# A change to a kernel

A Trainium2 kernel in raw Bass. Each change is traced through the code before it is run; then its result is given, and at the end why.

## The inputs

From the reference program:

~~~python
kernel_name = 'mk_conv_seq_d2_conv_nchw512_r2_df1198'
~~~

The reference program's inputs, by name, type and shape:

~~~text
x: float32 [4, 256, 32, 32]
L0_conv_wq: float32 [256, 256]
L0_conv_wk: float32 [256, 256]
L0_conv_wv: float32 [256, 256]
L0_conv_dw_kernel: float32 [768, 1, 5, 5]
L0_conv_pw_kernel: float32 [768, 8, 1, 1]
L0_conv_proj_kernel: float32 [256, 512, 1, 1]
L0_conv_bn_gamma: float32 [256]
L0_conv_bn_beta: float32 [256]
L0_conv_bn_mean: float32 [256]
L0_conv_bn_var: float32 [256]
L1_conv_f_w: float32 [256, 256]
L1_conv_f_b: float32 [256]
L1_conv_g_w: float32 [256, 256]
L1_conv_g_b: float32 [256]
L1_conv_h_w: float32 [256, 256]
L1_conv_h_b: float32 [256]
L1_conv_o_w: float32 [256, 256]
L1_conv_o_b: float32 [256]
~~~

## The kernel

This version passes the check below. Parts that the changes do not touch are left out, as marked.

~~~python
from contextlib import ExitStack
import numpy as np
import concourse.bass as bass
from concourse import mybir
ALU = mybir.AluOpType
ACT = mybir.ActivationFunctionType
AX = mybir.AxisListType
F32 = mybir.dt.float32
F32R = mybir.dt.float32r
P = 128
B = 4
C = 256
SIDE = 32
N = SIDE * SIDE
CK = C // P
HALF = N // 2
NB = N // P
D = 8
HEADS = C // D
HPT = P // D
TILES = 3 * CK
TAPS = 5
PAD = TAPS // 2
ROW = SIDE + PAD
IMG = (SIDE + 2 * PAD) * ROW + PAD
IMG += -IMG % 4
KV0 = PAD * ROW
RB = -(-SIDE * ROW // P)
SCW = P + 1
# ... lines 30 to 34 left out
NTAPS = TAPS * TAPS
MIDDLE = NTAPS // 2
TAP_ORDER = [MIDDLE] + [i for i in range(NTAPS) if i not in (MIDDLE, MIDDLE + 1)] + [MIDDLE + 1]
DVE_TILES = (2, 3, 0, 1)
POOL_TILES = (4, 5)
# ... lines 40 to 46 stand in the diff
PE_SHARED_TAPS = 10
PE_TAPS = [(PE_TILE, i) for i in range(NTAPS)] + [(PE_SHARED_TILE, i) for i in range(PE_SHARED_TAPS)]
# ... lines 49 to 51 left out
def pool_order(taps):
    own = [(t, i) for i in range(NTAPS) for t in POOL_TILES]
# ... lines 54 to 59 stand in the diff
FIRST_POOL_SEQ = pool_order([tap for tap in ALL_TAPS if tap not in PE_TAPS])
DVE_SEQ = [(t, i) for t in DVE_TILES for i in range(NTAPS) if (t, i) not in POOL_SEQ + LATE_SEQ]
DVE_TAPS, PRODUCTS = len(DVE_SEQ), len(POOL_SEQ)
# ... lines 63 to 66 left out
FIRST_ADD_SEQ = [tap for tap in FIRST_POOL_SEQ if tap not in POOL_STARTS]
POOL_ADDS = len(ADD_SEQ)
# ... lines 69 to 74 stand in the diff
TAPS_Q_RAW = (0, 1)
TAPS_MAX = (2, 2, 2, 2, 2, 2, 0, 1, 0, 0)
TAPS_ATT = (0, 0, 4, 4, 2, 2, 3, 5, 2, 1)
LATES_PWKV = (2, 1, 0, 1, 0, 1, 0, 0)
LATES_RAWKV = (3, 0, 0, 1, 6, 4, 5, 1)
PRODUCTS_RAWKV = (0, 0, 0, 1, 0, 1, 0, 0)
PRODUCTS_PWQ = 2
PRODUCTS_RAWQ = (0, 0, 1, 1)
PRODUCTS_KVT = (0, 0, 1, 0, 0, 1, 1, 1, 2)
PRODUCTS_MB = 3
PRODUCTS_X1 = (2, 1, 2, 0)
# ... lines 86 to 91 stand in the diff
FIRST_TAPS = 65
FIRST_WEIGHTS = 24
FIRST_PRODUCTS_RAWKV = (0, 0, 0, 1, 2, 0, 0, 2)
FIRST_PRODUCTS_KVT = (0, 1, 0, 0, 0, 0, 0, 0, 0)
FIRST_PRODUCTS_RAWQ = (0, 0, 0, 2)
FIRST_PRODUCTS_CONV = (10, 7, 6)
FIRST_PRODUCTS_M = 18
A_BANKS = 4
# ... lines 100 to 105 stand in the diff
QUARTER = N // QUARTERS
KD_STEP = HEADS + HPT
E_PAIR, T_PAIR = 0, 2
STORES = 4
def conv_seq_kernel(nc, x, wqkv, dw, pw, proj, bn, fgw, hw, ow, l1b, masks, out):
    with ExitStack() as ctx:
        def sb(name, shape, dt=F32):
# ... lines 113 to 119 stand in the diff
        t_lo = sb("t_lo", [P, CK, N], F32R)
        raw = sb("raw", [P, TILES, IMG])
        conv = sb("conv", [P, TILES, N])
        rows = sb("rows", [P, ROW_BUFS, N])
        q_raw = sb("q_raw", [P, 2, CK, N])
        prod = sb("prod", [P, PROD_BUFS, N])
        pt = sb("pt", [P, PT_BUFS, NB, P])
        kt = sb("kt", [P, RB, C])
        vt = sb("vt", [P, RB, CK, SCW + 1])
        x1 = sb("x1", [P, CK, N])
        x1_t = sb("x1_t", [P, NB, C])
        ht = sb("ht", [P, NB, C])
        wqkv_hi = sb("wqkv_hi", [P, CK, TILES * P], F32R)
        wqkv_lo = sb("wqkv_lo", [P, CK, TILES * P], F32R)
        fg = sb("fg", [P, CK, C])
# ... lines 135 to 137 left out
        proj_sb = sb("proj_sb", [P, 2 * CK, C])
        dw_sb = sb("dw_sb", [P, TILES, NTAPS])
        oh_w = sb("oh_w", [P, CK, C])
# ... lines 141 to 147 stand in the diff
        kd = sb("kd", [P, CK * KD_STEP])
        mb = sb("mb", [P, 2 * CK, C])
        den = sb("den", [P, QUARTER])
        stats = sb("stats", [P, CK, 2, 6])
        mv = sb("mv", [P, CK, 2])
        row_c = sb("row_c", [P, NB])
        late = rows[:, CK, :]
        qp = rows[:, 0:CK, :]
        ident = mask_sb[:, 0:P]
# ... lines 157 to 159 left out
        raw_img = raw[:, :, 0:(SIDE + 2 * PAD) * ROW].rearrange("p t (y x) -> p t y x", x=ROW)
# ... lines 161 to 167 left out
        bn_ve, bn_scale, bn_shift, minus_half = (small[:, i, 0:CK] for i in range(4))
        neg_max, row_sum, row_rcp = (small[:, i, :] for i in (5, 6, 7))
# ... lines 170 to 175 stand in the diff
        acc = ps[:, 6:8, :].rearrange("p a n -> p (a n)").rearrange("p (y x) -> p y x", x=SIDE)
        qkv_loaded = sem("qkv_loaded")
        conv_loaded = sem("conv_loaded")
        w_loaded = sem("w_loaded")
        x_loaded = sem("x_loaded")
        res_loaded = sem("res_loaded")
        stored = sem("stored")
        weights_hi = sem("weights_hi")
        weights_lo = sem("weights_lo")
        constants_set = sem("constants_set")
# ... lines 186 to 196 left out
        hi_ready = sem("hi_ready")
        lo_ready = sem("lo_ready")
        a_full = sem("a_full")
        a_free = sem("a_free")
        d_full = sem("d_full")
        d_free = sem("d_free")
        den_ready = sem("den_ready")
        bc_part = sem("bc_part")
        conv_dve = sem("conv_dve")
# ... lines 206 to 210 left out
        rstd_ready = sem("rstd_ready")
        x1_ready = sem("x1_ready")
        x1_hi = sem("x1_hi")
# ... lines 214 to 219 stand in the diff
        max_ready = sem("max_ready")
        exp_done = sem("exp_done")
# ... lines 222 to 225 left out
        A_AT, D_AT = {}, {}
        def lay_out(table, units, b, at):
            for name, n in units:
# ... lines 229 to 236 stand in the diff
            nx = b_ + 1 < B
# ... lines 238 to 252 stand in the diff
            return len(FIRST_POOL_SEQ) + (PRODUCTS + LATE) * b - PRODUCTS + n
        def add_count(b, n):
# ... lines 255 to 259 left out
        def a_bank(slot):
            return ps[:, slot % A_BANKS, :]
        def d_bank(slot):
            return ps[:, 4 + slot % D_BANKS, :]
        def split_lo(engine, b):
# ... lines 265 to 271 stand in the diff
        def weight(t, i):
            return dw_sb[:, t, TAP_ORDER[i]:TAP_ORDER[i] + 1]
        def tap_view(t, i):
            dy, dx = shift(i)
# ... lines 276 to 282 stand in the diff
        def inner(image, i):
            dy, dx = shift(i)
            return image[:, max(0, -dy):SIDE - max(0, dy), max(0, -dx):SIDE - max(0, dx)]
        def square(image):
            return image.rearrange("p (y x) -> p y x", x=SIDE)
        def diagonal(t, i):
            n = PE_TAPS.index((t, i))
            for buffer in (conv[:, PE_SHARED_TILE, :], ht[:, 0:4, :].rearrange("p a c -> p (a c)"),
# ... lines 291 to 293 left out
                n -= N // P
        block = ctx.enter_context(nc.Block())
# ... lines 296 to 302 stand in the diff
            load_x(0)
            sp.dma_start(mask_sb[:], masks).then_inc(conv_loaded, 16)
            sp.dma_start(dw_sb[:], dw).then_inc(conv_loaded, 16)
            sp.dma_start(bn_sb[:], bn).then_inc(conv_loaded, 16)
            sp.dma_start(l1b_sb[:], l1b).then_inc(w_loaded, 16)
            sp.dma_start(fg_st, fgw).then_inc(w_loaded, 16)
            sp.dma_start(hw_st, hw).then_inc(w_loaded, 16)
# ... lines 310 to 325 stand in the diff
                    sp.wait_ge(d_free, D_AT["v", b] + (q + 1) * NB // STORES)
                    sp.dma_start(out[b][:, blocks, :], x1_t[:, blocks, :]).then_inc(stored, 16)
            sp.wait_ge(stored, 16 * STORES * B)
        @block.tensor
        def _(pe):
            def a_slot(slot):
                if slot >= A_BANKS:
                    pe.wait_ge(a_free, slot - A_BANKS + 1)
                return a_bank(slot)
            def d_slot(slot):
                if slot >= D_BANKS:
                    pe.wait_ge(d_free, slot - D_BANKS + 1)
                return d_bank(slot)
            def split_product(dst, terms, before_lo=lambda: None):
                for k, (lh, ll, rh, rl) in enumerate(terms):
                    pe.matmul(dst, lh, rh, start=(k == 0), stop=False)
                    pe.matmul(dst, ll, rh, start=False, stop=False)
                before_lo()
# ... lines 344 to 366 stand in the diff
                    for i in range(taps):
                        dst, view = square(bank), tap_view(t, i)
                        y0, y1 = h * SIDE // 2, (h + 1) * SIDE // 2
                        if i > 0:
                            dy, dx = shift(i)
                            y0, y1 = max(y0, -dy), min(y1, SIDE - dy)
# ... lines 373 to 378 left out
                    mm.then_inc(a_full, 1)
            def scores(slot, kv_done, blocks):
                pe.wait_ge(a_free, kv_done)
                dst = d_slot(slot)
                for h in range(CK):
                    for j in range(blocks):
                        mm = pe.matmul(dst[:, h * C:h * C + SCW], kt[:, j, h * P:(h + 1) * P],
                                       vt[:, j, h, 0:SCW], start=(j == 0), stop=(j == blocks - 1))
                mm.then_inc(d_full, 1)
# ... lines 388 to 393 left out
            def denominators(slot, scores_slot, q, q_done):
                pe.wait_ge(d_free, scores_slot + 1)
                pe.wait_ge(a_free, q_done)
                dst = d_slot(slot)
                for h in range(CK):
                    for g in range(QUARTERS):
                        mm = pe.matmul(dst[HEADS * g:HEADS * (g + 1), 0:QUARTER], kd[:, HEADS * h:HEADS * (h + 1)],
                                       q[:, h, g * QUARTER:(g + 1) * QUARTER], start=(h == 0), stop=(h == CK - 1))
                mm.then_inc(d_full, 1)
# ... lines 403 to 409 left out
            def spread_denominators(slot, dens, h):
# ... lines 411 to 422 left out
                mm.then_inc(d_full, 2)
            def energy(b, i):
                if i > 0:
                    pe.wait_ge(exp_done, NB * b + i)
# ... lines 427 to 434 left out
            def p_transposes(b, i):
                pe.wait_ge(exp_done, NB * b + i + 1)
# ... lines 437 to 442 stand in the diff
                                          ident)
                    mm.then_inc(t_full, 1)
            def values(b, i):
                pe.wait_ge(t_free, 16 * b + 2 * (i + 1))
                dst = d_slot(D_AT["v", b] + i)
                for j in range(NB):
                    mm = pe.matmul(dst[:, 0:C], pt[:, i % PT_BUFS, j, :], ht[:, j, :],
                                   start=(j == 0), stop=(j == NB - 1))
# ... lines 451 to 457 stand in the diff
                        mm = pe.matmul(dst[:, i * C:(i + 1) * C], x1[:, k, n], oh_w[:, k, :],
                                       start=(k == 0), stop=(k == CK - 1))
                mm.then_inc(d_full, 1)
            def body(b):
                with_next = b + 1 < B
                pe.wait_ge(conv_dve, dve_count(b, KV_TAPS))
                pe.wait_ge(conv_pool, add_count(b, POOL_ADDS))
                for j in range(A_PWKV):
                    dst = a_slot(A_AT["pwkv", b] + j)
                    for t in range(CK, TILES):
                        c0 = (t - CK) * P
                        mm = pe.matmul(dst[:, c0:c0 + P], conv[:, t, j * P:(j + 1) * P], pw_sb[:, t, :],
# ... lines 470 to 483 stand in the diff
                            pe.wait_ge(conv_pool, late_add_count(b, LATE - 1))
# ... lines 485 to 500 stand in the diff
                    dst = d_slot(D_AT["proj", b] + u)
# ... lines 502 to 505 left out
                    mm.then_inc(d_full, 1)
                if with_next:
                    score_transposes(A_AT["st_raw", b + 1], D_AT["sc_raw", b + 1])
                output_weights(b, 0)
# ... lines 510 to 517 stand in the diff
                    for i in range(2):
                        for k in range(CK):
# ... lines 520 to 556 stand in the diff
                    spread_denominators(D_AT["bc_raw", b + 1], 2 * b + 3, 0)
# ... lines 558 to 561 left out
                for i in range(2, NB):
                    if i == NB // 2:
                        pe.wait_ge(d_free, D_AT["t", b] + D_T)
# ... lines 565 to 567 left out
                p_transposes(b, NB - 1)
                values(b, NB - 2)
# ... lines 570 to 576 stand in the diff
                    mm = pe.matmul(ps[:, 4, m * C:(m + 1) * C], hw_st[:, k, m * P:(m + 1) * P], ow_st[:, k, :],
# ... lines 578 to 585 left out
            for m in range(CK):
                cols = slice(m * P, (m + 1) * P)
# ... lines 588 to 592 left out
            for m in range(CK):
                cols = slice(m * P, (m + 1) * P)
# ... lines 595 to 600 left out
            for k in range(CK):
# ... lines 602 to 609 stand in the diff
            diagonal_conv(A_AT["conv_shared", 0], PE_SHARED_TILE, PE_SHARED_TAPS)
# ... lines 611 to 618 left out
                body(b)
        @block.scalar
        def _(act):
            def split_x(b):
# ... lines 623 to 639 stand in the diff
                for n in range(first, min(last, len(seq))):
                    t, i = seq[n]
                    if (t, i) in POOL_STARTS:
                        act.wait_ge(a_free, image_drained(b, t))
                        if b:
                            act.wait_ge(a_full, conv_read(b - 1, t))
                        dst, part = conv[:, t, :], False
                    else:
                        m = adds.index((t, i))
                        if b:
                            act.wait_ge(conv_pool, add_count(b, max(m - PROD_BUFS + 1, 0)))
                        elif m >= PROD_BUFS:
                            act.wait_ge(conv_pool, m - PROD_BUFS + 1)
                        dst, part = prod[:, m % PROD_BUFS, :], True
                    product(dst, t, i, part)
            def product(dst, t, i, part):
# ... lines 656 to 658 left out
                act.activation(dst, view, ACT.Copy, scale=weight(t, i)).then_inc(prod_ready, 1)
            def late_products(b, first, last):
                for n in range(first, min(last, LATE)):
# ... lines 662 to 674 stand in the diff
            def fused_weights(slot, kind):
                act.wait_ge(a_full, slot + 1)
                act.copy(mb[:, CK * kind:CK * (kind + 1), :],
                         a_bank(slot).rearrange("p (h m) -> p h m", h=CK)).then_inc(a_free, 1)
            def diagonal_conv(slot, t):
                for h in range(A_CONV):
                    act.wait_ge(a_full, slot + h + 1)
                    act.copy(conv[:, t, h * HALF:(h + 1) * HALF], a_bank(slot + h)).then_inc(a_free, 1)
            def body(b):
                with_next = b + 1 < B
                done, late_done = [0], [0]
                def lates(n):
                    late_products(b, late_done[0], late_done[0] + n)
                    late_done[0] += n
                def products(n):
                    if with_next and n:
# ... lines 691 to 704 stand in the diff
                    u = A_AT["pwq", b] + i
                    act.wait_ge(a_full, u + 1)
                    act.activation(qp[:, t, h * HALF:(h + 1) * HALF], a_bank(u), ACT.Relu).then_inc(a_free, 1)
                score_transposes(A_AT["st_pw", b])
                products(PRODUCTS_PWQ)
# ... lines 710 to 718 stand in the diff
                mm.then_inc(res_biased, 1)
                fused_weights(A_AT["mb_pw", b], 1)
                products(PRODUCTS_MB)
                for u, (c, h) in enumerate(UNITS):
                    cols = slice(h * HALF, (h + 1) * HALF)
                    act.wait_ge(x1_ready, D_PROJ * b + u + 1)
                    act.copy(x1[:, c, cols], d_bank(D_AT["proj", b] + u))
                    act.activation(hi[:, c, cols], d_bank(D_AT["proj", b] + u), ACT.Copy).then_inc(x1_hi, 1)
# ... lines 727 to 732 left out
                for u in range(A_X1T):
                    s = A_AT["x1t", b] + u
                    act.wait_ge(a_full, s + 1)
# ... lines 736 to 747 stand in the diff
                    products(PRODUCTS_T[u])
                def exps(i):
                    act.wait_ge(max_ready, NB * b + i + 1)
# ... lines 751 to 755 left out
                def transposed(i):
                    if i >= PT_BUFS:
                        act.wait_ge(d_full, D_AT["v", b] + i - PT_BUFS + 1)
# ... lines 759 to 773 left out
            act.activation(wqkv_hi[:], wqkv_st, ACT.Copy).then_inc(weights_hi, 1)
            split_x(0)
            done = [0]
            def products(n):
                conv_products(0, done[0], done[0] + n)
# ... lines 779 to 791 stand in the diff
            products(FIRST_PRODUCTS_CONV[1])
# ... lines 793 to 802 left out
        def _(dve):
            steps = [0]
            def step(op):
                op.then_inc(dve_step, 1)
                steps[0] += 1
                dve.wait_ge(dve_step, steps[0])
# ... lines 809 to 842 left out
            def scores(slot):
                dve.wait_ge(d_full, slot + 1)
                src = d_bank(slot).rearrange("p (h c) -> p h c", h=CK)
                dve.tensor_tensor(s_masked[:], src[:, :, 0:P], mask_blk.unsqueeze(1).to_broadcast([P, CK, P]), ALU.mult)
                heads = kd.rearrange("p (h g) -> p h g", g=KD_STEP)[:, :, 0:HPT]
                dve.tensor_tensor(heads, mask_head.unsqueeze(1).to_broadcast([P, CK, HPT]),
                                  src[:, :, P:P + 1].to_broadcast([P, CK, HPT]), ALU.mult).then_inc(d_free, 1)
            def denominators(slot):
                dve.wait_ge(d_full, slot + 1)
                dve.tensor_scalar(den[:], d_bank(slot)[:, 0:QUARTER], ATT_EPS, None, ALU.add).then_inc(d_free, 1)
                dve.wait_ge(d_free, slot + 1)
                dve.reciprocal(den[:], den[:]).then_inc(den_ready, 1)
            def scaled_queries(slot, q, t):
                for h in range(2):
                    u = 2 * t + h
                    cols = slice(h * HALF, (h + 1) * HALF)
                    dve.wait_ge(d_full, slot + u + 1)
                    dve.tensor_tensor(q[:, t, cols], q[:, t, cols], d_bank(slot + u), ALU.mult).then_inc(d_free, 1)
            def body(b):
                with_next = b + 1 < B
                done = [0]
                def taps(n):
                    if with_next:
                        last = min(done[0] + n, DVE_TAPS - CARRY)
                        conv_taps(b + 1, done[0], last)
                        done[0] = last
# ... lines 869 to 880 left out
                for u, (c, h) in enumerate(UNITS):
                    cols = slice(h * HALF, (h + 1) * HALF)
                    bank = d_bank(D_AT["proj", b] + u)
                    dve.wait_ge(d_full, D_AT["proj", b] + u + 1)
                    dve.scalar_tensor_tensor(bank, bank, bn_scale[:, c:c + 1], x1[:, c, cols],
                                             ALU.mult, ALU.add).then_inc(x1_ready, 1)
                    taps(TAPS_PROJ[2 * u])
                    dve.wait_ge(x1_hi, D_PROJ * b + u + 1)
                    op = dve.bn_stats(stats[:, c, h, :], x1[:, c, cols])
                    if h == 1:
                        step(op)
                        step(dve.bn_aggr(mv[:, c, :], stats[:, c, :, :]))
                        dve.tensor_scalar(stat_ve[:, c:c + 1], mv[:, c, 1:2], NORM_EPS, None,
                                          ALU.add).then_inc(var_ready, 1)
# ... lines 895 to 911 stand in the diff
                for k in range(CK):
# ... lines 913 to 929 stand in the diff
                    dve.scalar_tensor_tensor(t_lo[:, c, cols], d_bank(D_AT["t", b] + u),
# ... lines 931 to 939 stand in the diff
                        dve.tensor_reduce(neg_max[:, i:i + 1], ps[:, E_PAIR:E_PAIR + 2, :].rearrange("p a n -> p (a n)"),
                                          AX.X, ALU.max, negate=True).then_inc(row_max, 1)
                        dve.wait_ge(row_max, NB * b + i + 1)
                        dve.tensor_scalar(neg_max[:, i:i + 1], neg_max[:, i:i + 1], row_c[:, i:i + 1],
                                          row_c[:, i:i + 1], ALU.subtract, ALU.add).then_inc(max_ready, 1)
# ... lines 945 to 948 left out
                    if 1 <= i <= NB:
                        dve.wait_ge(exp_done, NB * b + i)
# ... lines 951 to 991 left out
        def _(pool):
# ... lines 993 to 996 left out
            def add(total, m, i):
# ... lines 998 to 1036 left out
def kernel(x, L0_conv_wq, L0_conv_wk, L0_conv_wv, L0_conv_dw_kernel, L0_conv_pw_kernel, L0_conv_proj_kernel,
# ... lines 1038 to 1042 left out
    kind, head, d = np.meshgrid(np.arange(3), np.arange(HEADS), np.arange(D), indexing="ij")
# ... lines 1044 to 1077 left out
~~~

## The check

Each version is built for the chip and then run in the instruction-level simulator with its race detector on. The run must end, and the outputs must be finite and agree with the reference within bounds. A version can fail by a data race, a semaphore race, a deadlock, NaN or inf, wrong values, a read of memory that it has not written, or a refusal by the build. The simulator fills memory that was never written with NaN and refuses most reads of bytes that still belong to an earlier tile.

## Change 1, to the kernel above

~~~diff
--- before.py
+++ after.py
@@ -40,7 +40,7 @@
 SHARED_TILE = 1
 LATE = 10
 SHARED_TAPS = 7
-PROD_BUFS = 3
+PROD_BUFS = 5
 KV_TILES = (2, 4, 5, 3)
 Q_TILES = (0, 1)
 PE_TILE, PE_SHARED_TILE = 5, 0
@@ -54,6 +54,7 @@
     for i in range(SHARED_TAPS):
         own.insert(SHARED_AT + 2 * i, (SHARED_TILE, LATE + i))
     return [tap for tap in own if tap in taps]
+SPLIT_TILES = (SHARED_TILE,)
 LATE_SEQ = [(SHARED_TILE, i) for i in range(LATE)]
 ALL_TAPS = [(t, i) for t in range(TILES) for i in range(NTAPS)]
 POOL_SEQ = pool_order(ALL_TAPS)
@@ -69,6 +70,7 @@
 TAPS_SCORES_PW, TAPS_DEN_PW, TAPS_SCORES_RAW, TAPS_DEN_RAW = 10, 4, 1, 0
 TAPS_Q_PW = (2, 3)
 TAPS_PROJ = (0, 1, 0, 0, 0, 0, 1, 2)
+TAPS_STAT = 0
 TAPS_HT = (0, 2, 0, 2)
 TAPS_FOLD = (1, 0)
 TAPS_T = (0, 2, 0, 1)
@@ -86,6 +88,7 @@
 PRODUCTS_X1T = (0, 2, 1, 0)
 PRODUCTS_FOLD = 1
 PRODUCTS_T = (1, 2, 0, 3)
+ROWS_AT = (3, 3, 2, 0)
 PRODUCTS_EXP = (2, 3, 4, 1, 1, 2, 1, 0, 0, 1)
 PRODUCTS_ATT = (1, 2, 2, 1, 1, 4, 3, 5, 0, 3)
 RSTD_AT = (15, 15)
@@ -100,6 +103,9 @@
 D_BANKS = 2
 A_RAWKV, A_RAWQ, A_KVT, A_PWQ, A_PWKV, A_X1T = 2 * len(KV_TILES), 2 * len(Q_TILES), RB, 2 * CK, NB, NB // 2
 A_CONV = 2
+A_TB = 2
+MIX = "qkkqkkqkkqkkk"
+DEN_AT = 3
 D_BC, D_PROJ, D_T, D_HT = 2 * CK, 2 * CK, 2 * CK, NB // 2
 UNITS = [(0, 0), (1, 0), (0, 1), (1, 1)]
 QUARTERS = 4
@@ -113,7 +119,6 @@
             return ctx.enter_context(nc.sbuf_tensor(name, shape, dt))
         def sem(name):
             return ctx.enter_context(nc.semaphore(name))
-        x_in = sb("x_in", [P, CK, N])
         hi = sb("hi", [P, CK, N], F32R)
         lo = sb("lo", [P, CK, N], F32R)
         t_hi = sb("t_hi", [P, CK, N], F32R)
@@ -141,7 +146,7 @@
         mask_sb = sb("mask_sb", [P, 2 * P + HPT + CK * P])
         bn_sb = sb("bn_sb", [P, 4, CK])
         l1b_sb = sb("l1b_sb", [P, 4, CK])
-        small = sb("small", [P, 16, 8])
+        small = sb("small", [P, 18, 8])
         oh_b = sb("oh_b", [P, C])
         s_masked = sb("s_masked", [P, CK, P])
         s_t = sb("s_t", [P, CK, P])
@@ -170,6 +175,7 @@
         u_b, row_v, row_c0 = small[:, 11, 0:CK], small[:, 11, CK:2 * CK], small[:, 11, 2 * CK:2 * CK + 1]
         rstd_mean, rstd_v, rstd_mean_v, t_b = (small[:, i, 0:CK] for i in range(12, 16))
         ones = small[:, 4, 0:1]
+        mean_terms, row_terms = small[:, 16, 0:CK + 1], small[:, 17, 0:NB]
         stat_ve, stat_rstd = (small[:, i, 0:CK] for i in (8, 9))
         bn_tmp = small[:, 10, 0:CK]
         ps = ctx.enter_context(nc.psum_tensor("ps", [P, 8, 512], F32))
@@ -214,6 +220,8 @@
         stat_products = sem("stat_products")
         fold_ready = sem("fold_ready")
         fold_hi_ready = sem("fold_hi_ready")
+        t_bias_ready = sem("t_bias_ready")
+        row_consts = sem("row_consts")
         t_hi_ready = sem("t_hi_ready")
         e_full = sem("e_full")
         row_max = sem("row_max")
@@ -229,8 +237,15 @@
                 table[name, b] = at
                 at += n
             return at
+        def lay_out_mixed(b, at):
+            A_RQ[b] = [at + i for i, kind in enumerate(MIX) if kind == "q"]
+            A_KT[b] = [at + i for i, kind in enumerate(MIX) if kind == "k"]
+            return at + len(MIX)
+        A_RQ, A_KT = {}, {}
         a_end = lay_out(A_AT, [("raw_kv", A_RAWKV), ("kvt", A_KVT), ("raw_q", A_RAWQ), ("conv", A_CONV),
                                ("conv_shared", A_CONV), ("st_raw", 1), ("mb_raw", 1)], 0, 0)
+        A_KT[0] = [A_AT["kvt", 0] + j for j in range(A_KVT)]
+        A_RQ[0] = [A_AT["raw_q", 0] + u for u in range(A_RAWQ)]
         d_end = lay_out(D_AT, [("sc_raw", 1), ("den_raw", 1), ("bc_raw", D_BC)], 0, 0)
         A_FIRST, D_FIRST = a_end, d_end
         for b_ in range(B):
@@ -238,15 +253,21 @@
             a_end = lay_out(A_AT, [("pwkv", A_PWKV)], b_, a_end)
             a_end = lay_out(A_AT, [("raw_kv", A_RAWKV * nx)], b_ + 1, a_end)
             a_end = lay_out(A_AT, [("pwq", A_PWQ), ("st_pw", 1)], b_, a_end)
-            a_end = lay_out(A_AT, [("raw_q", A_RAWQ * nx), ("kvt", A_KVT * nx)], b_ + 1, a_end)
+            if nx:
+                a_end = lay_out_mixed(b_ + 1, a_end)
             a_end = lay_out(A_AT, [("mb_pw", 1)], b_, a_end)
             a_end = lay_out(A_AT, [("st_raw", nx), ("mb_raw", nx)], b_ + 1, a_end)
-            a_end = lay_out(A_AT, [("x1t", A_X1T)], b_, a_end)
+            a_end = lay_out(A_AT, [("x1t", A_X1T), ("tb", A_TB), ("row", 1)], b_, a_end)
+            assert A_AT["row", b_] % A_BANKS >= T_PAIR
             d_end = lay_out(D_AT, [("sc_pw", 1), ("den_pw", 1), ("bc_pw", D_BC)], b_, d_end)
             d_end = lay_out(D_AT, [("sc_raw", nx)], b_ + 1, d_end)
-            d_end = lay_out(D_AT, [("proj", D_PROJ), ("ht", D_HT), ("fold", 1), ("row", 1), ("t", D_T)], b_, d_end)
-            d_end = lay_out(D_AT, [("den_raw", nx), ("bc_raw", D_BC * nx)], b_ + 1, d_end)
+            d_end = lay_out(D_AT, [("proj", D_PROJ), ("ht", D_HT // 2), ("fold", 1), ("ht2", D_HT // 2)], b_, d_end)
+            d_end = lay_out(D_AT, [("den_raw", nx)], b_ + 1, d_end)
+            d_end = lay_out(D_AT, [("t", D_T)], b_, d_end)
+            d_end = lay_out(D_AT, [("bc_raw", D_BC * nx)], b_ + 1, d_end)
             d_end = lay_out(D_AT, [("v", NB)], b_, d_end)
+        def ht_slot(b, u):
+            return D_AT["ht", b] + u if u < D_HT // 2 else D_AT["ht2", b] + u - D_HT // 2
         def dve_count(b, n):
             return DVE_TAPS * b + n
         def product_count(b, n):
@@ -265,7 +286,7 @@
             for h in range(2):
                 engine.wait_ge(hi_ready, 2 * b + h + 1)
                 cols = slice(h * HALF, (h + 1) * HALF)
-                engine.tensor_tensor(lo[:, :, cols], x_in[:, :, cols], hi[:, :, cols].bitcast(F32),
+                engine.tensor_tensor(lo[:, :, cols], q_raw[:, b % 2, :, cols], hi[:, :, cols].bitcast(F32),
                                      ALU.subtract).then_inc(lo_ready, 1)
         def shift(i):
             return TAP_ORDER[i] // TAPS - PAD, TAP_ORDER[i] % TAPS - PAD
@@ -276,7 +297,7 @@
             o = (PAD + dy) * ROW + PAD + dx
             return raw[:, t, o:o + SIDE * ROW].rearrange("p (y x) -> p y x", x=ROW)[:, :, 0:SIDE]
         def image_drained(b, t):
-            return (A_AT["raw_q", b] + 2 * (Q_TILES.index(t) + 1) if t in Q_TILES
+            return (A_RQ[b][2 * Q_TILES.index(t) + 1] + 1 if t in Q_TILES
                     else A_AT["raw_kv", b] + 2 * (KV_TILES.index(t) + 1))
         def conv_read(b, t):
             return A_AT["pwq", b] + A_PWQ if t in Q_TILES else A_AT["pwkv", b] + A_PWKV
@@ -296,7 +317,7 @@
         @block.sync
         def _(sp):
             def load_x(b):
-                sp.dma_start(x_in[:], x[b]).then_inc(x_loaded, 16)
+                sp.dma_start(q_raw[:, b % 2], x[b]).then_inc(x_loaded, 16)
             def load_residual(b):
                 sp.dma_start(x1[:], x[b]).then_inc(res_loaded, 16)
             sp.dma_start(wqkv_st, wqkv).then_inc(qkv_loaded, 16)
@@ -310,16 +331,15 @@
             sp.dma_start(ow_st, ow).then_inc(w_loaded, 16)
             sp.dma_start(pw_sb[:], pw).then_inc(w_loaded, 16)
             sp.dma_start(proj_sb[:], proj).then_inc(w_loaded, 16)
-            sp.wait_ge(lo_ready, 2)
             load_x(1)
             sp.wait_ge(a_free, A_FIRST)
             load_residual(0)
             for b in range(B):
                 if b + 2 < B:
-                    sp.wait_ge(lo_ready, 2 * (b + 2))
+                    sp.wait_ge(d_full, D_AT["proj", b] + D_PROJ)
                     load_x(b + 2)
                 if b + 1 < B:
-                    sp.wait_ge(d_full, D_AT["row", b] + 1)
+                    sp.wait_ge(a_full, A_AT["row", b] + 1)
                     load_residual(b + 1)
                 for q in range(STORES):
                     blocks = slice(q * NB // STORES, (q + 1) * NB // STORES)
@@ -344,23 +364,25 @@
                 for k, (lh, ll, rh, rl) in enumerate(terms):
                     mm = pe.matmul(dst, lh, rl, start=False, stop=(k == len(terms) - 1))
                 return mm
-            def raw_qkv(b, slot, tiles):
-                for u in range(2 * len(tiles)):
-                    t, h = tiles[u // 2], u % 2
-                    if u < 2:
-                        pe.wait_ge(lo_ready, 2 * b + h + 1)
-                    cols = slice(h * HALF, (h + 1) * HALF)
-                    split_product(a_slot(slot + u), [
-                        (wqkv_hi[:, k, t * P:(t + 1) * P], wqkv_lo[:, k, t * P:(t + 1) * P],
-                         hi[:, k, cols], lo[:, k, cols]) for k in range(CK)]).then_inc(a_full, 1)
-            def kv_transposes(b):
-                pe.wait_ge(a_free, A_AT["raw_kv", b] + A_RAWKV)
-                for j in range(A_KVT):
-                    dst = a_slot(A_AT["kvt", b] + j)
-                    for t in range(CK, TILES):
-                        c0 = (t - CK) * P
-                        mm = pe.transpose(dst[:, c0:c0 + P], raw[:, t, KV0 + j * P:KV0 + (j + 1) * P], ident)
-                    mm.then_inc(a_full, 1)
+            def raw_unit(b, slot, tiles, u):
+                t, h = tiles[u // 2], u % 2
+                if u < 2:
+                    pe.wait_ge(lo_ready, 2 * b + h + 1)
+                cols = slice(h * HALF, (h + 1) * HALF)
+                split_product(a_slot(slot), [
+                    (wqkv_hi[:, k, t * P:(t + 1) * P], wqkv_lo[:, k, t * P:(t + 1) * P],
+                     hi[:, k, cols], lo[:, k, cols]) for k in range(CK)]).then_inc(a_full, 1)
+            def raw_kv(b):
+                for u in range(A_RAWKV):
+                    raw_unit(b, A_AT["raw_kv", b] + u, KV_TILES, u)
+            def kv_transposes(b, j):
+                if j == 0:
+                    pe.wait_ge(a_free, A_AT["raw_kv", b] + A_RAWKV)
+                dst = a_slot(A_KT[b][j])
+                for t in range(CK, TILES):
+                    c0 = (t - CK) * P
+                    mm = pe.transpose(dst[:, c0:c0 + P], raw[:, t, KV0 + j * P:KV0 + (j + 1) * P], ident)
+                mm.then_inc(a_full, 1)
             def diagonal_conv(slot, t, taps):
                 for h in range(A_CONV):
                     bank = a_slot(slot + h)
@@ -437,6 +459,8 @@
                 for u in range(2):
                     if i > 0:
                         pe.wait_ge(t_free, 16 * b + 2 * (i - 1) + u + 1)
+                    elif u == 0:
+                        pe.wait_ge(a_free, A_AT["row", b] + 1)
                     for j in range(4):
                         key = (4 * u + j) * P
                         mm = pe.transpose(ps[:, T_PAIR + u, j * P:(j + 1) * P], rows[:, i % ROW_BUFS, key:key + P],
@@ -451,7 +475,7 @@
                 mm.then_inc(d_full, 1)
             def output_weights(b, u):
                 pe.wait_ge(x1_hi, D_PROJ * b + (CK if u < D_HT // 2 else D_PROJ))
-                dst = d_slot(D_AT["ht", b] + u)
+                dst = d_slot(ht_slot(b, u))
                 for i in range(2):
                     n = slice((2 * u + i) * P, (2 * u + i + 1) * P)
                     for k in range(CK):
@@ -470,14 +494,15 @@
                                        start=True, stop=True)
                     mm.then_inc(a_full, 1)
                 if with_next:
-                    raw_qkv(b + 1, A_AT["raw_kv", b + 1], KV_TILES)
+                    raw_kv(b + 1)
                 scores(D_AT["sc_pw", b], A_AT["pwkv", b] + A_PWKV, NB)
                 for i in range(A_PWQ):
                     t, h = i // 2, i % 2
                     cols = slice(h * HALF, (h + 1) * HALF)
                     dst = a_slot(A_AT["pwq", b] + i)
-                    if i == 0:
-                        pe.wait_ge(conv_dve, dve_count(b, DVE_TAPS))
+                    if h == 0:
+                        pe.wait_ge(conv_dve, dve_count(b, DVE_SEQ.index((t, NTAPS - 1)) + 1 if t not in SPLIT_TILES
+                                                       else DVE_TAPS))
                     mm = pe.matmul(dst, pw_sb[:, t, :], conv[:, t, cols], start=True, stop=(t != SHARED_TILE))
                     if t == SHARED_TILE:
                         if h == 0:
@@ -485,16 +510,19 @@
                         mm = pe.matmul(dst, pw_sb[:, t, :], late[:, cols], start=False, stop=True)
                     mm.then_inc(a_full, 1)
                 score_transposes(A_AT["st_pw", b], D_AT["sc_pw", b])
-                if with_next:
-                    raw_qkv(b + 1, A_AT["raw_q", b + 1], Q_TILES)
-                denominators(D_AT["den_pw", b], D_AT["sc_pw", b], qp, A_AT["pwq", b] + A_PWQ)
-                if with_next:
-                    kv_transposes(b + 1)
+                units = MIX if with_next else ""
+                for n in range(max(len(units), DEN_AT + 1)):
+                    if n == DEN_AT:
+                        denominators(D_AT["den_pw", b], D_AT["sc_pw", b], qp, A_AT["pwq", b] + A_PWQ)
+                    if units[n:n + 1] == "q":
+                        raw_unit(b + 1, A_AT["st_pw", b] + 1 + n, Q_TILES, units[:n].count("q"))
+                    elif units[n:n + 1] == "k":
+                        kv_transposes(b + 1, units[:n].count("k"))
                 spread_denominators(D_AT["bc_pw", b], 2 * b + 2, 0)
                 fused_weights(A_AT["mb_pw", b], A_AT["st_pw", b], 1)
                 spread_denominators(D_AT["bc_pw", b], 2 * b + 2, 1)
                 if with_next:
-                    scores(D_AT["sc_raw", b + 1], A_AT["kvt", b + 1] + A_KVT, RB)
+                    scores(D_AT["sc_raw", b + 1], A_KT[b + 1][-1] + 1, RB)
                 pe.wait_ge(a_free, A_AT["mb_pw", b] + 1)
                 pe.wait_ge(d_free, D_AT["bc_pw", b] + D_BC)
                 for u, (c, h) in enumerate(UNITS):
@@ -510,8 +538,6 @@
                 output_weights(b, 1)
                 if with_next:
                     fused_weights(A_AT["mb_raw", b + 1], A_AT["st_raw", b + 1], 0)
-                output_weights(b, 2)
-                output_weights(b, 3)
                 pe.wait_ge(x1_hi, D_PROJ * (b + 1))
                 for u in range(A_X1T):
                     dst = a_slot(A_AT["x1t", b] + u)
@@ -520,37 +546,44 @@
                             n = (2 * u + i) * P
                             mm = pe.transpose(dst[:, i * C + k * P:i * C + (k + 1) * P], x1[:, k, n:n + P], ident)
                     mm.then_inc(a_full, 1)
+                dst = a_slot(A_AT["tb", b])
+                pe.wait_ge(stat_products, b + 1)
+                for c in range(CK):
+                    for k in range(CK):
+                        mm = pe.matmul(dst[:, c:c + 1], fg[:, k, c * P:(c + 1) * P], rstd_mean[:, k:k + 1],
+                                       start=(k == 0), stop=(k == CK - 1))
+                for k in range(CK):
+                    mm = pe.matmul(dst[:, CK:CK + 1], rstd_mean_v[:, k:k + 1].to_broadcast([P, P]), ones,
+                                   start=(k == 0), stop=(k == CK - 1))
+                mm.then_inc(a_full, A_TB)
                 dst = d_slot(D_AT["fold", b])
+                pe.wait_ge(rstd_ready, CK * (b + 1))
                 for c in range(CK):
-                    pe.wait_ge(rstd_ready, CK * b + c + 1)
                     for k in range(CK):
                         mm = pe.matmul(dst[:, k * C + c * P:k * C + (c + 1) * P],
                                        stat_rstd[:, c:c + 1].to_broadcast([P, P]), ident, start=True, stop=True)
                 mm.then_inc(d_full, 1)
-                dst = d_slot(D_AT["row", b])
-                pe.wait_ge(stat_products, b + 1)
-                for c in range(CK):
-                    for k in range(CK):
-                        mm = pe.matmul(dst[:, NB + c:NB + c + 1], fg[:, k, c * P:(c + 1) * P], rstd_mean[:, k:k + 1],
-                                       start=(k == 0), stop=(k == CK - 1))
-                for k in range(CK):
-                    mm = pe.matmul(dst[:, NB + CK:NB + CK + 1], rstd_mean_v[:, k:k + 1].to_broadcast([P, P]), ones,
-                                   start=(k == 0), stop=(k == CK - 1))
-                for i in range(NB):
-                    for k in range(CK):
-                        mm = pe.matmul(dst[:, i:i + 1], x1[:, k, i * P:(i + 1) * P], rstd_v[:, k:k + 1],
-                                       start=(k == 0), stop=(k == CK - 1))
-                mm.then_inc(d_full, 1)
+                output_weights(b, 2)
+                output_weights(b, 3)
+                if with_next:
+                    denominators(D_AT["den_raw", b + 1], D_AT["sc_raw", b + 1], q_raw[:, (b + 1) % 2],
+                                 A_RQ[b + 1][-1] + 1)
+                terms = a_slot(A_AT["row", b])
+                blocks = 0
                 pe.wait_ge(d_free, D_AT["fold", b] + 1)
                 for u, (c, h) in enumerate(UNITS):
                     cols, m = slice(h * HALF, (h + 1) * HALF), slice(c * P, (c + 1) * P)
                     split_product(d_slot(D_AT["t", b] + u),
                                   [(fold_hi[:, k, m], fold_lo[:, k, m], hi[:, k, cols], lo[:, k, cols])
                                    for k in range(CK)]).then_inc(d_full, 1)
-                if with_next:
-                    denominators(D_AT["den_raw", b + 1], D_AT["sc_raw", b + 1], q_raw[:, (b + 1) % 2],
-                                 A_AT["raw_q", b + 1] + A_RAWQ)
-                pe.wait_ge(a_free, A_AT["x1t", b] + A_X1T)
+                    for i in range(blocks, blocks + ROWS_AT[u]):
+                        for k in range(CK):
+                            mm = pe.matmul(terms[:, i:i + 1], x1[:, k, i * P:(i + 1) * P], rstd_v[:, k:k + 1],
+                                           start=(k == 0), stop=(k == CK - 1))
+                        if i == NB - 1:
+                            mm.then_inc(a_full, 1)
+                    blocks += ROWS_AT[u]
+                pe.wait_ge(a_free, A_AT["row", b])
                 pe.wait_ge(d_free, D_AT["t", b] + CK)
                 energy(b, 0)
                 if with_next:
@@ -570,7 +603,7 @@
                 values(b, NB - 1)
                 pe.wait_ge(t_free, 16 * (b + 1))
             pe.wait_ge(weights_lo, 1)
-            raw_qkv(0, A_AT["raw_kv", 0], KV_TILES)
+            raw_kv(0)
             pe.wait_ge(w_loaded, W_LOADS)
             for m in range(CK):
                 for k in range(CK):
@@ -602,8 +635,10 @@
                 mm = pe.matmul(vec[:, 2 * CK:2 * CK + 1], f_b[:, k:k + 1].to_broadcast([P, P]), g_b[:, k:k + 1],
                                start=(k == 0), stop=(k == CK - 1))
             mm.then_inc(vec_full, 1)
-            kv_transposes(0)
-            raw_qkv(0, A_AT["raw_q", 0], Q_TILES)
+            for j in range(A_KVT):
+                kv_transposes(0, j)
+            for u in range(A_RAWQ):
+                raw_unit(0, A_RQ[0][u], Q_TILES, u)
             pe.wait_ge(a_free, A_AT["raw_q", 0] + A_RAWQ)
             pe.wait_ge(diagonals_ready, 1)
             diagonal_conv(A_AT["conv", 0], PE_TILE, NTAPS)
@@ -623,17 +658,18 @@
                 act.wait_ge(x_loaded, 16 * (b + 1))
                 for h in range(2):
                     cols = slice(h * HALF, (h + 1) * HALF)
-                    act.activation(hi[:, :, cols], x_in[:, :, cols], ACT.Copy).then_inc(hi_ready, 1)
-            def raw_qkv(b, slot, tiles, products):
-                for u in range(2 * len(tiles)):
-                    t, h = tiles[u // 2], u % 2
-                    act.wait_ge(a_full, slot + u + 1)
-                    src = a_bank(slot + u)
-                    if t < CK:
-                        act.activation(q_raw[:, b % 2, t, h * HALF:(h + 1) * HALF], src, ACT.Relu)
-                    y0 = PAD + h * SIDE // 2
-                    act.copy(raw_img[:, t, y0:y0 + SIDE // 2, PAD:PAD + SIDE],
-                             src.rearrange("p (y x) -> p y x", x=SIDE)).then_inc(a_free, 1)
+                    act.activation(hi[:, :, cols], q_raw[:, b % 2, :, cols], ACT.Copy).then_inc(hi_ready, 1)
+            def raw_unit(b, slot, t, h):
+                act.wait_ge(a_full, slot + 1)
+                src = a_bank(slot)
+                if t < CK:
+                    act.activation(q_raw[:, b % 2, t, h * HALF:(h + 1) * HALF], src, ACT.Relu)
+                y0 = PAD + h * SIDE // 2
+                act.copy(raw_img[:, t, y0:y0 + SIDE // 2, PAD:PAD + SIDE],
+                         src.rearrange("p (y x) -> p y x", x=SIDE)).then_inc(a_free, 1)
+            def raw_kv(b, products):
+                for u in range(A_RAWKV):
+                    raw_unit(b, A_AT["raw_kv", b] + u, KV_TILES[u // 2], u % 2)
                     products(u)
             def conv_products(b, first, last):
                 seq, adds = (POOL_SEQ, ADD_SEQ) if b else (FIRST_POOL_SEQ, FIRST_ADD_SEQ)
@@ -662,13 +698,11 @@
                     if n > 0:
                         act.wait_ge(conv_pool, late_add_count(b, max(n - PROD_BUFS, 0)))
                     product(late if n == 0 else prod[:, (n - 1) % PROD_BUFS, :], *LATE_SEQ[n], n > 0)
-            def keys_values(slot, units, products):
-                for j in range(units):
-                    act.wait_ge(a_full, slot + j + 1)
-                    src = a_bank(slot + j)
-                    act.activation(kt[:, j, :], src[:, 0:C], ACT.Relu)
-                    act.copy(vt[:, j, :, 0:P], src[:, C:2 * C].rearrange("p (h d) -> p h d", h=CK)).then_inc(a_free, 1)
-                    products(j)
+            def keys_values(slot, j):
+                act.wait_ge(a_full, slot + 1)
+                src = a_bank(slot)
+                act.activation(kt[:, j, :], src[:, 0:C], ACT.Relu)
+                act.copy(vt[:, j, :, 0:P], src[:, C:2 * C].rearrange("p (h d) -> p h d", h=CK)).then_inc(a_free, 1)
             def score_transposes(slot):
                 act.wait_ge(a_full, slot + 1)
                 act.copy(s_t[:], a_bank(slot)[:, 0:C].rearrange("p (h m) -> p h m", h=CK)).then_inc(a_free, 1)
@@ -691,14 +725,13 @@
                         lates(LATE)
                         conv_products(b + 1, done[0], done[0] + n)
                         done[0] += n
-                def spread(counts):
-                    return lambda u: products(counts[u])
-                keys_values(A_AT["pwkv", b], A_PWKV, lambda u: lates(LATES_PWKV[u]))
+                for j in range(A_PWKV):
+                    keys_values(A_AT["pwkv", b] + j, j)
+                    lates(LATES_PWKV[j])
                 if with_next:
                     act.wait_ge(conv_dve, dve_count(b, KV_TAPS))
                     act.wait_ge(conv_pool, add_count(b, POOL_ADDS))
-                    raw_qkv(b + 1, A_AT["raw_kv", b + 1], KV_TILES,
-                            lambda u: (lates(LATES_RAWKV[u]), products(PRODUCTS_RAWKV[u])))
+                    raw_kv(b + 1, lambda u: (lates(LATES_RAWKV[u]), products(PRODUCTS_RAWKV[u])))
                 lates(LATE)
                 for i in range(A_PWQ):
                     t, h = i // 2, i % 2
@@ -710,9 +743,17 @@
                 if with_next:
                     act.wait_ge(conv_dve, dve_count(b, DVE_TAPS))
                     act.wait_ge(conv_pool, late_add_count(b, LATE - 1))
-                    raw_qkv(b + 1, A_AT["raw_q", b + 1], Q_TILES, spread(PRODUCTS_RAWQ))
                     act.wait_ge(d_full, D_AT["sc_pw", b] + 1)
-                    keys_values(A_AT["kvt", b + 1], A_KVT, spread(PRODUCTS_KVT))
+                    u, j = 0, 0
+                    for kind in MIX:
+                        if kind == "q":
+                            raw_unit(b + 1, A_RQ[b + 1][u], Q_TILES[u // 2], u % 2)
+                            products(PRODUCTS_RAWQ[u])
+                            u += 1
+                        else:
+                            keys_values(A_KT[b + 1][j], j)
+                            products(PRODUCTS_KVT[j])
+                            j += 1
                 act.wait_ge(res_loaded, 16 * (b + 1))
                 for k in range(CK):
                     mm = act.activation(x1[:, k, :], x1[:, k, :], ACT.Identity, bias=bn_shift[:, k:k + 1])
@@ -736,12 +777,17 @@
                     act.copy(x1_t[:, 2 * u:2 * u + 2, :],
                              a_bank(s).rearrange("p (i c) -> p i c", i=2)).then_inc(a_free, 1)
                     products(PRODUCTS_X1T[u])
+                act.wait_ge(a_full, A_AT["tb", b] + A_TB)
+                act.copy(mean_terms, a_bank(A_AT["tb", b])[:, 0:CK + 1]).then_inc(a_free, A_TB)
                 act.wait_ge(fold_ready, b + 1)
                 act.activation(fold_hi[:], d_bank(D_AT["fold", b]).rearrange("p (k m) -> p k m", k=CK),
                                ACT.Copy).then_inc(fold_hi_ready, 1)
                 products(PRODUCTS_FOLD)
-                act.wait_ge(d_free, D_AT["row", b] + 1)
+                act.wait_ge(t_bias_ready, b + 1)
                 for u, (c, h) in enumerate(UNITS):
+                    if u == D_T - 1:
+                        act.wait_ge(a_full, A_AT["row", b] + 1)
+                        act.copy(row_terms, a_bank(A_AT["row", b])[:, 0:NB]).then_inc(a_free, 1)
                     act.wait_ge(d_full, D_AT["t", b] + u + 1)
                     act.activation(t_hi[:, c, h * HALF:(h + 1) * HALF], d_bank(D_AT["t", b] + u),
                                    ACT.Identity, bias=t_b[:, c:c + 1]).then_inc(t_hi_ready, 1)
@@ -779,13 +825,17 @@
                 done[0] += n
             act.wait_ge(conv_loaded, CONV_LOADS)
             act.wait_ge(images_cleared, 1)
-            raw_qkv(0, A_AT["raw_kv", 0], KV_TILES, lambda u: products(FIRST_PRODUCTS_RAWKV[u]))
+            raw_kv(0, lambda u: products(FIRST_PRODUCTS_RAWKV[u]))
             act.wait_ge(oh_full, 1)
             act.copy(oh_w[:], ps[:, 4, :].rearrange("p (k m) -> p k m", k=CK)).then_inc(oh_w_ready, 1)
             act.wait_ge(fg_full, 1)
             act.copy(fg[:], ps[:, 5, :].rearrange("p (k m) -> p k m", k=CK)).then_inc(fg_ready, 1)
-            keys_values(A_AT["kvt", 0], A_KVT, lambda u: products(FIRST_PRODUCTS_KVT[u]))
-            raw_qkv(0, A_AT["raw_q", 0], Q_TILES, lambda u: products(FIRST_PRODUCTS_RAWQ[u]))
+            for j in range(A_KVT):
+                keys_values(A_KT[0][j], j)
+                products(FIRST_PRODUCTS_KVT[j])
+            for u in range(A_RAWQ):
+                raw_unit(0, A_RQ[0][u], Q_TILES[u // 2], u % 2)
+                products(FIRST_PRODUCTS_RAWQ[u])
             split_x(1)
             products(FIRST_PRODUCTS_CONV[0])
             diagonal_conv(A_AT["conv", 0], PE_TILE)
@@ -895,17 +945,19 @@
                     dve.tensor_tensor(lo[:, c, cols], bank, hi[:, c, cols].bitcast(F32),
                                       ALU.subtract).then_inc(d_free, 1)
                     taps(TAPS_PROJ[2 * u + 1])
-                for u in range(D_HT):
-                    s = D_AT["ht", b] + u
-                    if u == D_HT // 2:
-                        dve.wait_ge(rstd_ready, CK * (b + 1))
-                        step(dve.tensor_tensor(rstd_mean, stat_rstd, mv[:, :, 0], ALU.mult))
-                        dve.tensor_tensor(rstd_v, stat_rstd, row_v, ALU.mult)
-                        dve.tensor_tensor(rstd_mean_v, rstd_mean, row_v, ALU.mult).then_inc(stat_products, 1)
+                def transformed(u):
+                    s = ht_slot(b, u)
                     dve.wait_ge(d_full, s + 1)
                     dve.tensor_tensor(ht[:, 2 * u:2 * u + 2, :], d_bank(s).rearrange("p (i c) -> p i c", i=2),
                                       oh_b[:].unsqueeze(1).to_broadcast([P, 2, C]), ALU.add).then_inc(d_free, 1)
                     taps(TAPS_HT[u])
+                transformed(0)
+                transformed(1)
+                dve.wait_ge(rstd_ready, CK * (b + 1))
+                step(dve.tensor_tensor(rstd_mean, stat_rstd, mv[:, :, 0], ALU.mult))
+                dve.tensor_tensor(rstd_v, stat_rstd, row_v, ALU.mult)
+                dve.tensor_tensor(rstd_mean_v, rstd_mean, row_v, ALU.mult).then_inc(stat_products, 1)
+                taps(TAPS_STAT)
                 s = D_AT["fold", b]
                 folded = d_bank(s).rearrange("p (k m) -> p k m", k=CK)
                 dve.wait_ge(d_full, s + 1)
@@ -913,17 +965,18 @@
                     op = dve.scalar_tensor_tensor(folded[:, k, :], fg[:, k, :], stat_rstd[:, k:k + 1], folded[:, k, :],
                                                   ALU.mult, ALU.mult)
                 op.then_inc(fold_ready, 1)
+                dve.wait_ge(a_free, A_AT["tb", b] + A_TB)
+                step(dve.tensor_tensor(t_b, u_b, mean_terms[:, 0:CK], ALU.subtract))
+                dve.tensor_tensor(t_b, t_b, stat_rstd, ALU.mult).then_inc(t_bias_ready, 1)
                 taps(TAPS_FOLD[0])
                 dve.wait_ge(fold_hi_ready, b + 1)
                 dve.tensor_tensor(fold_lo[:], folded, fold_hi[:].bitcast(F32), ALU.subtract).then_inc(d_free, 1)
-                s = D_AT["row", b]
-                dve.wait_ge(d_full, s + 1)
-                bank = d_bank(s)
-                step(dve.tensor_tensor(t_b, u_b, bank[:, NB:NB + CK], ALU.subtract))
-                step(dve.tensor_tensor(t_b, t_b, stat_rstd, ALU.mult))
-                dve.tensor_scalar(row_c[:], bank[:, 0:NB], bank[:, NB + CK:NB + CK + 1], row_c0,
-                                  ALU.subtract, ALU.add).then_inc(d_free, 1)
                 taps(TAPS_FOLD[1])
+                transformed(2)
+                transformed(3)
+                if with_next:
+                    denominators(D_AT["den_raw", b + 1])
+                    taps(TAPS_DEN_RAW)
                 for u, (c, h) in enumerate(UNITS):
                     cols = slice(h * HALF, (h + 1) * HALF)
                     dve.wait_ge(t_hi_ready, D_T * b + u + 1)
@@ -931,9 +984,10 @@
                                              t_b[:, c:c + 1], t_hi[:, c, cols].bitcast(F32),
                                              ALU.add, ALU.subtract).then_inc(d_free, 1)
                     taps(TAPS_T[u])
-                if with_next:
-                    denominators(D_AT["den_raw", b + 1])
-                    taps(TAPS_DEN_RAW)
+                dve.wait_ge(a_free, A_AT["row", b] + 1)
+                dve.tensor_scalar(row_c[:], row_terms, mean_terms[:, CK:CK + 1], row_c0,
+                                  ALU.subtract, ALU.add).then_inc(row_consts, 1)
+                dve.wait_ge(row_consts, b + 1)
                 for i in range(NB + 2):
                     if i < NB:
                         dve.wait_ge(e_full, NB * b + i + 1)
~~~

### Trace

1. Hunks in order.
   - PROD_BUFS goes 3→5. New constants are SPLIT_TILES, TAPS_STAT, ROWS_AT, A_TB, MIX and DEN_AT.
   - x_in is removed and `small` grows to 18 rows, giving mean_terms and row_terms. New semaphores are t_bias_ready and row_consts.
   - Slot tables: a mixed raw_q/kvt order, plus A slots tb and row. The D order becomes proj, ht(2), fold, ht2(2), den_raw, t, bc_raw.
   - x now lands in `q_raw[:, b % 2]`. The sync queue loses `sp.wait_ge(lo_ready, 2)`, load_x(b+2) waits on proj, and the residual waits on row.
   - PE: raw_unit and kv_transposes are single units, the pwq wait is per tile, tb comes before fold, row terms sit among the t products, and den_raw moves up.
   - ACT: mixed drains, plus copies of mean_terms and row_terms. DVE: stat products, fold, t_b, ht2, den_raw, t, then row_c.

2. Space. x_in held 2·1024·4 = 8192 bytes. Two more prod buffers cost 8192, and `small` grows 2·8·4 = 64. Net growth is 64 bytes. ROW_BUFS and PT_BUFS are left out, so no total can be formed, and a rise of 64 bytes gives little ground for a refusal.

3. A slots. The prologue uses 8+9+4+2+2+1+1 = 27. For b=0: pwkv 27–34, raw_kv(1) 35–42, pwq 43–46, st_pw 47, MIX 48–60, mb_pw 61, st_raw 62, mb_raw 63, x1t 64–67, tb 68–69, row 70, end 71. MIX has 4 q and 9 k. PE writes q at `A_AT["st_pw", b] + 1 + n`, which is 48+n and equals A_RQ's first entry at n=0. ACT walks the same MIX, so counts and banks agree.

4. Is the assertion `A_AT["row", b_] % A_BANKS >= T_PAIR` met? 70%4 = 2. Each batch with a successor adds 44, giving 114 and 158, both 2. For b=3, starting at 159: pwkv to 167, pwq to 171, st 171, mb 172, x1t 173–176, tb 177–178, row 179; 179%4 = 3. It holds.

5. Does energy(b,0) overwrite live banks? It uses banks 0 and 1 after `pe.wait_ge(a_free, A_AT["row", b])`, so tb is drained (its copy adds A_TB=2). Row terms are in bank 2 or 3. The first p_transposes waits `A_AT["row", b] + 1`. Both banks are protected.

6. Row terms. ROWS_AT 3,3,2,0 gives i = 0–2, 3–5, 6–7, so a_full rises after t unit 2. ACT waits for it at u == 3, before draining t unit 3. PE never needs that drain to issue the rows, so no cycle. Each column's k group closes before the next start=True; a start clears bits and not data, as the Trainium skill states for PSUM, so finished columns remain.

7. D slots. PE order is proj, ht0, ht1, fold, ht2, ht3, den_raw, t0–t3. DVE frees in the same order: transformed(0), (1), fold_lo, transformed(2), (3), denominators, t. With two banks, ht3 waits for fold to be freed. fold_lo needs fold_hi, which needs fold_ready, which precedes `dve.wait_ge(a_free, tb + A_TB)`. ACT copies tb before waiting for fold_ready, and PE issues tb before fold. stat_products precedes DVE's fold wait. No cycle appears.

8. New small data. mean_terms is written by ACT and its a_free increment gates DVE's `t_b`. t_b is stepped between its two operations, and t_bias_ready gates ACT's bias read. row_terms is gated by `A_AT["row", b] + 1`. row_c is followed by a row_consts wait. All are SBUF or PSUM reads by ACT or DVE, legal for those engines.

9. pwq wait. Tile 0 waits DVE_SEQ.index((0,24))+1 = 75 and tile 1 waits for all 83. In steady batches that is tile 0's last tap. In batch 0, PE takes ten of tile 0's taps, and the lines that adjust conv_dve there are left out, so this place stays undecided.

10. q_raw reuse. Can raw_q's Relu overwrite x before `split_lo` has read it? Every raw_q product of b follows `pe.wait_ge(lo_ready, 2 * b + h + 1)` for both halves, and the Relu follows a_full. Can load_x(2) hit q_raw[0] while proj(0) reads it? It waits `d_full, D_AT["proj", b] + D_PROJ`, and PE products complete in order. den_raw of b+1 reads the other half. All three close.

11. x1 is read by the ht, x1t, ht2 and row products on PE, the last being row. `a_full, A_AT["row", b] + 1` follows them in order.

12. The removed block on sync had one wait: `sp.wait_ge(lo_ready, 2)` before load_x(1). It protected x_in, but what else did it order? lo_ready=2 needs split_lo(0), which needs hi_ready 2, which needs ACT past `act.wait_ge(x_loaded, 16 * (b + 1))` at b=0. So load 1's increments could not start before the wait for 16 had been met.

13. Now the queue issues wqkv, load_x(0), mask, dw, bn, l1b, fgw, hw, ow, pw, proj, load_x(1), with no wait anywhere; the numbering shows no unprinted line between. Both x loads do `.then_inc(x_loaded, 16)`. Does issue order on one queue save it? The Trainium skill on DMA says completion is not FIFO per issuing engine, and that two in-flight DMAs sharing a semaphore can let a wait pass before the first has landed. Nine transfers between make the mix less likely, but no edge excludes it.

14. Consequence: x_loaded ≥ 16 at split_x(0) can be met by part of load 0 plus part of load 1, or by load 1 alone. ACT would then read `q_raw[:, 0]` with bytes of x[0] still in flight. The unordered increment is present on every run, since load_x(1) does not depend on ACT.

15. Do other shared semaphores excuse it? conv_loaded and w_loaded are waited for at CONV_LOADS and W_LOADS, names for whole totals whose values are left out; SP's last wait on stored is for 16·STORES·B, its full total. Loads 2 and 3 of x follow proj(0) and proj(1), after raw_kv(1) and raw_kv(2) waited for lo_ready, hence after x_loaded 32 and 48. Only loads 0 and 1 are open.

16. Prod rings: conv_products uses m % PROD_BUFS with a wait on m − PROD_BUFS + 1, and late products wait n − PROD_BUFS; both scale to 5. The pool's read index is left out.

17. Weighing. Slots, banks and new small buffers close. The open fault is the prologue's x_loaded, where a wait for 16 can be met by increments of two transfers. It comes with the first load, before anything else. A detector should report a semaphore race first, with the stale read of q_raw as its effect. The remaining doubt is whether the checker treats one queue's transfers as ordered.

Verdict before the run: it fails with a semaphore race (chance of passing: 24 in 100).

### Result

The version failed with a semaphore race.

~~~text
SemaphoreRace: Activation (I-3006) waits for semaphore $103 x_loaded >= 16, which can be met by SP (I-53) (incremented it to 16) and also by SP (I-63) (incremented it to 32): on hardware the wait may pass after either.
~~~

## Trying a fix

Steps 12 to 14 found this. SP I-53 is `load_x(0)`, raising x_loaded to 16; SP I-63 is `load_x(1)`, raising it to 32; Activation I-3006 is the wait in `split_x(0)`. While both loads count on `x_loaded` and the wait stays at 16, the second increment must follow that wait, or the first load's completion.

~~~diff
--- before.py
+++ after.py
@@ -332,4 +332,5 @@
             sp.dma_start(pw_sb[:], pw).then_inc(w_loaded, 16)
             sp.dma_start(proj_sb[:], proj).then_inc(w_loaded, 16)
+            sp.wait_ge(lo_ready, 2)
             load_x(1)
             sp.wait_ge(a_free, A_FIRST)
~~~

`lo_ready` reaches 2 only after both halves of `hi` for batch 0, hence after the Activation wait for 16, so the increments of `load_x(1)` follow that wait. SP has issued every weight load by then, so no cycle appears, and no count or space changes. Loads 2 and 3 already follow the earlier waits. The risk is a second fault hidden behind this one, in left-out staging buffers, diagonals or the conv_dve count of batch 0. Chance of passing: 83 in 100.

The patched version passed the check.

The run confirms that the restored wait closes the race and that no second fault shows under the check; the patched version was not run on a chip. The patch cures the fault but adds more order than needed: `sp.wait_ge(x_loaded, 16)` before `load_x(1)` would give the missing edge. It gives up the overlap of load 1 with `split_x(0)` and `split_lo` of batch 0, though `q_raw[:, 1]` is a separate half.

## Why change 1 failed

The rule that decides the case is in the Trainium skill's DMA page: completion is not FIFO per issuing engine, and two transfers in flight on one semaphore can fill each other's count. In the passing kernel the deleted `sp.wait_ge(lo_ready, 2)` kept load 1 behind the wait in `split_x(0)`. On a chip, by the page, `split_x(0)` of the failing version could read bytes of `q_raw[:, 0]` that have not landed (not run).

The trace in hindsight. The forecast before the first run was right. Step 12 decided it, by asking what else the removed wait ordered; steps 13 and 14 followed it to the shared count. The recount agrees with 27 prologue slots, 44 per batch with a successor, row slots 70, 114, 158 and 179, 75 and 83 DVE taps, and nine transfers between the loads. The result settles the doubt of step 17: here the checker does not treat the increments of the two loads on x_loaded as ordered by their one queue. The patched version passes with everything else unchanged, so under the check it also settles the space of step 2, the tile 0 wait of step 9 and the pool's read index of step 16. Those three, and the values of CONV_LOADS and W_LOADS in step 15, rested on left-out lines.

To carry over. When double-buffering a load removes the wait between two DMAs, check whether that wait also kept their increments of a shared semaphore apart; separate destinations do not, while one semaphore per buffer in flight, or issuing the second load only after the first load's full count has arrived or after the consumer's wait for that count, does.
